# A change to a kernel

A Trainium2 kernel in raw Bass. Each change is traced through the code before it is run; then its result is given, and at the end why.

## The inputs

The reference program's inputs, by name, type and shape:

~~~text
x: float32 [4, 1024, 256]
ctx_768: float32 [4, 64, 192]
mask_BxS2_bk0: bool [4, 64]
L0_attn_W_charge: float32 [1, 256]
L0_attn_b_charge: float32 [1]
L0_attn_W_shell: float32 [64, 256]
L0_attn_b_shell: float32 [64]
L0_attn_omega: float32 [32, 64]
L0_attn_rff_bias: float32 [32]
L0_attn_W_combine: float32 [64, 320]
L0_attn_W_v: float32 [256, 256]
L0_attn_b_v: float32 [256]
L0_attn_W_out: float32 [256, 256]
L0_attn_b_out: float32 [256]
L0_attn_log_temp: float32 []
L0_xattn_W_q: float32 [256, 512]
L0_xattn_W_k: float32 [192, 512]
L0_xattn_W_v: float32 [192, 512]
L0_xattn_W_o: float32 [512, 256]
L0_xattn_b_o: float32 [256]
L0_ffn_Wr: float32 [256, 8]
L0_ffn_br: float32 [8]
L0_ffn_W1: float32 [8, 256, 1024]
L0_ffn_b1: float32 [8, 1024]
L0_ffn_W2: float32 [8, 1024, 256]
L0_ffn_b2: float32 [8, 256]
L1_attn_w_q: float32 [16, 64, 256]
L1_attn_w_k: float32 [16, 64, 256]
L1_attn_w_v: float32 [16, 64, 256]
L1_attn_w_o: float32 [256, 1024]
L1_xattn_Wq: float32 [256, 256]
L1_xattn_bq: float32 [256]
L1_xattn_Wkv: float32 [512, 192]
L1_xattn_bkv: float32 [512]
L1_xattn_Wo: float32 [256, 256]
L1_xattn_bo: float32 [256]
L1_ffn_w_gate: float32 [1024, 256]
L1_ffn_w_up: float32 [1024, 256]
L1_ffn_w_down: float32 [256, 1024]
~~~

## The kernel

This version passes the check below. Parts that the changes do not touch are left out, as marked.

~~~python
from contextlib import ExitStack
import math
import concourse.bass as bass
from concourse import mybir
P = 128
B, T, D = 4, 1024, 256
NT = T // P
DC = D // P
HALF = 512
CTX, CK = 192, 64
SHELL, RFF, ORDERS, COMB = 64, 32, 5, 64
FF = 1024
# ... lines 13 to 16 left out
SD = 64
HP = 8
NPH = 6
NQ = HP // 2
# ... lines 21 to 40 left out
def decoder_kernel(nc, a, out):
    ctx = ExitStack()
    with ctx:
# ... lines 44 to 49 left out
        xn = sb("xn", [P, NT, D])
# ... lines 51 to 116 left out
        S = arena([
# ... lines 118 to 123 left out
            ("s_lqk", [P, HP, 2, DC * P], F32), ("s_lqkh", [P, HP, 2, DC * P], F32R),
            ("s_lv", [P, NQ, DC, 2 * P], F32), ("s_lvh", [P, NQ, DC, 2 * P], F32R), ("s_lsq", [P, NQ, DC, 2 * P], F32)])
# ... lines 126 to 158 left out
        L = arena([
# ... lines 160 to 164 left out
            ("l_w", [P, 2, 2, 2, DC, P], F32R), ("l_wv", [P, 2, DC, 2 * P], F32R), ("l_wo", [P, 2, D], F32)])
# ... lines 166 to 200 left out
        def f32(ap):
            return ap.bitcast(F32)
# ... lines 203 to 645 left out
        def x_pe_kv(pe, cr, b):
            _, wk, wv, _, _, _, _ = cross_w(cr)
            pe.wait_ge(s_ctx, b * 48 + 48)
            for j, w in enumerate((wk, wv)):
# ... lines 650 to 721 left out
        def x_pe(pe, cr, b):
# ... lines 723 to 726 left out
            else:
                pe.wait_ge(*lower(b, ("B", 0, 1)))
# ... lines 729 to 883 left out
                        tok = slice(t * P, (t + 1) * P)
                        last = mm3(pe, o, M["m_hh"][:, f, tok], M["m_hl"][:, f, tok], M["m_w2h"][:, f, :], M["m_w2l"][:, f, :],
                                   f == 0, f == FC - 1)
                    last.then_inc(m_sem["dn"], 1)
        def m_a(s, b):
            for f in range(2):
                if f == 0:
                    s.wait_ge(m_sem["w1a"], b * 16 + 16)
                else:
                    s.wait_ge(m_sem["w1"], b * 48 + 48)
                s.copy(M["m_w1h"][:, :, f * HALF:(f + 1) * HALF], M["m_w1"][:, :, f * HALF:(f + 1) * HALF]).then_inc(m_sem["w1h"], 1)
            s.wait_ge(m_sem["w2"], b * 16 + 16)
            s.copy(M["m_w2h"][:], M["m_w2"][:]).then_inc(m_sem["w2h"], 1)
            for n in range(2 * FC):
                s.wait_ge(m_sem["up"], b * 2 * FC + n + 1)
                if n >= 2:
                    s.wait_ge(m_sem["hl"], b * 2 * FC + n - 1)
                s.activation(M["m_h"][:, n % 2, :], ps[:, n % 4, :], ACT.Relu, bias=M["m_b1"][:, n % FC:n % FC + 1]).then_inc(m_sem["h"], 1)
        def m_v(v, b):
            v.wait_ge(m_sem["mean"], b + 1)
            v.tensor_scalar(M["m_mean"][:], ps[:, 0:2, 0], 1.0 / T, None, ALU.mult).then_inc(m_sem["meanv"], 1)
            v.wait_ge(m_sem["sc"], b + 1)
            v.tensor_tensor(M["m_sc"][:], ps[0:1, 2, 0:EXPERTS], br[:], ALU.add)
            v.drain()
            v.max(M["m_top"][:], M["m_sc"][:])
            v.drain()
            v.max_index(M["m_idx"][:], M["m_top"][:], M["m_sc"][:]).then_inc(m_sem["idx"], 1)
        def m_v_expert(v, b):
            ln_lo(v, b, 2)
            for f in range(2):
                cols = slice(f * HALF, (f + 1) * HALF)
                v.wait_ge(m_sem["w1h"], b * 2 + f + 1)
                v.tensor_tensor(M["m_w1l"][:, :, cols], M["m_w1"][:, :, cols], f32(M["m_w1h"][:, :, cols]), ALU.subtract).then_inc(m_sem["w1l"], 1)
            v.wait_ge(m_sem["w2h"], b + 1)
            v.tensor_tensor(M["m_w2l"][:], M["m_w2"][:], f32(M["m_w2h"][:]), ALU.subtract).then_inc(m_sem["w2l"], 1)
            v.wait_ge(s_xb, b * 4 + 3)
            for n in range(2 * FC):
                v.wait_ge(m_sem["h"], b * 2 * FC + n + 1)
                if n == FC:
                    v.wait_ge(m_sem["dn"], b * NT + 4)
                v.tensor_copy(M["m_hh"][:, n % FC, :], M["m_h"][:, n % 2, :]).then_inc(m_sem["hh"], 1)
                v.wait_ge(m_sem["hh"], b * 2 * FC + n + 1)
                v.tensor_tensor(M["m_hl"][:, n % FC, :], M["m_h"][:, n % 2, :], f32(M["m_hh"][:, n % FC, :]), ALU.subtract).then_inc(m_sem["hl"], 1)
                if n % FC == FC - 1:
                    for t in range(4):
                        k = n // FC * 4 + t
                        v.wait_ge(m_sem["dn"], b * NT + k + 1)
                        v.tensor_tensor(x[:, k, :], x[:, k, :], ps[:, 4 + k % 2, 0:D], ALU.add).then_inc(s_xu, 1)
                        ln_step(v, b, 3, x, k)
        def m_g(g, b):
            g.wait_ge(s_xn, b * (NPH * NT) + 3 * NT)
            g.wait_ge(m_sem["w1"], b * 48 + 48)
            g.tensor_tensor(x[:], x[:], M["m_b2"][:].unsqueeze(1).to_broadcast([P, NT, D]), ALU.add).then_inc(s_xb, 1)
        def m_sp(sp, b):
            sp.wait_ge(m_sem["idx"], b + 1)
            sp.sem_inc(m_sem["seen"], 1)
            e = sp.value_load(M["m_idx"][0:1, 0:1], min_val=0, max_val=EXPERTS - 1)
            sp.dma_start(M["m_w1"][:, :, 0:HALF], a["m_w1"][bass.ds(e, 1), :, 0:HALF].rearrange("o (c p) f -> p (o c) f", p=P)).then_inc(m_sem["w1a"], 16)
            sp.dma_start(M["m_w1"][:, :, HALF:FF], a["m_w1"][bass.ds(e, 1), :, HALF:FF].rearrange("o (c p) f -> p (o c) f", p=P)).then_inc(m_sem["w1"], 16)
            sp.dma_start(M["m_b1"][:], a["m_b1"][bass.ds(e, 1)].rearrange("o p f -> p (o f)")).then_inc(m_sem["w1"], 16)
            sp.dma_start(M["m_b2"][:], a["m_b2"][bass.ds(e, 1)].to_broadcast([P, D])).then_inc(m_sem["w1"], 16)
            sp.dma_start(M["m_w2"][:], a["m_w2"][bass.ds(e, 1)].rearrange("o (c p) f -> p (o c) f", p=P)).then_inc(m_sem["w2"], 16)
        ORDER = (7, 0, 6, 1, 5, 2, 4, 3)
        SLOT = tuple(ORDER.index(i) for i in range(NT))
        bl1 = [(h, i) for h in range(2) for i in ORDER]
        NB1 = len(bl1)
        NB = NB1 * HP
        l_sem = {k: sem(f"l_{k}") for k in (
            "w0", "w1", "wv", "wod",
            "made", "upper", "lower", "dup0", "dup1",
            "score", "max", "exp", "rc",
            "hi", "lo", "pt0", "pt1", "pt2", "pt3", "pv",
            "o", "wo", "zero")}
        q_ = l_sem
        def own(h):
            return (slice(0, 64), slice(64, 128)) if h == 0 else (slice(64, 128), slice(0, 64))
        def halves(hf):
            return slice(hf * HALF, (hf + 1) * HALF)
        CONTEXT = {0: ("C", 0, 0), 4: ("M", 0, 0), 5: ("M", 0, 1), 6: ("M", 1, 0), 7: ("M", 1, 1),
                   8: ("U", 0, 0), 9: ("U", 0, 1), 10: ("U", 0, 2), 11: ("U", 0, 3), 12: ("B", 0, 0), 13: ("B", 0, 1)}
# ... lines 964 to 980 stand in the diff
        LAST_BANK = {("T", HP - 1, 0): 7, ("T", HP - 1, 1): 6}
        order_of_tasks = list(FIRST_BANK) + [t for j in range(HP) for k in range(NB1) for t in [l_tasks(j, k)] if t] + list(LAST_BANK)
        in_bank5 = [t for t in order_of_tasks if t not in LAST_BANK]
        def counted(kinds):
            return {t: n + 1 for n, t in enumerate(t for t in order_of_tasks if t[0] in kinds)}
        N_MADE, N_UPPER, N_LOWER = counted("KQVTOCMUB"), counted("KQVTMUB"), counted("KQVOCMUB")
        def made(b, t):
            return q_["made"], b * len(N_MADE) + N_MADE[t]
        def upper(b, t):
            return q_["upper"], b * len(N_UPPER) + N_UPPER[t]
        def lower(b, t):
            return q_["lower"], b * len(N_LOWER) + N_LOWER[t]
        def l_bank(t):
            return {**FIRST_BANK, **LAST_BANK}.get(t, 5)
        def l_ring(k):
            return (k // 2) % 2
        def l_banks(k):
            first = 2 * l_ring(k) if k % 2 == 0 else 4
            return ps[:, first:first + 2 - k % 2, :].rearrange("p a b -> p (a b)")
        def l_numer(k):
            return (L["l_pb"] if k % 2 == 0 else L["l_ps"])[:, l_ring(k), :]
        def l_parts(k):
            return (L["l_phb"] if k % 2 == 0 else L["l_phs"])[:, l_ring(k), :]
        def l_turned(k):
            return (L["l_ptb"] if k % 2 == 0 else L["l_pts"])[:, l_ring(k), :, :]
        l_oT = xin[:].rearrange("p (n t) d -> p n (t d)", n=2)
        l_o = xn[:].rearrange("p t d -> p (t d)")[:, 0:T].rearrange("p (s e) -> p s e", e=P)
        l_kC = xn[:].rearrange("p t d -> p (t d)")[:, T:2 * T].rearrange("p (c w) -> p c w", c=2)
        l_bias = X2["e_b2"]
        l_x = xn[:].rearrange("p t d -> p (t d)")[:, T:2 * T].bitcast(F32R)
        def turned(b, g):
            return q_[f"pt{g % 4}"], (b * (NB // 4) + g // 4 + 1) * 16
        def l_make(pe, b, t):
            kind, n, g = t
# ... lines 1015 to 1027 stand in the diff
                        last = mm3(pe, bank[:, u * 2 * P:(u + 1) * 2 * P], xTh[:, c, tok], xTl[:, c, tok],
                                   L["l_wv"][:, 0, c, :], L["l_wv"][:, 1, c, :], c == 0, c == DC - 1)
            elif kind == "T":
                pe.wait_ge(q_["o"], b * 4 * HP + 4 * n + 4)
                for u in range(4):
                    last = pe.transpose(bank[:, u * P:(u + 1) * P], l_o[:, SLOT[4 * g + u], :], idf[:])
            elif kind == "C":
                pe.wait_ge(s_ctx, b * 48 + 48)
                for m, w in enumerate((x1_wk, x1_wv)):
                    for c in range(2):
                        o = bank[:, (2 * m + c) * CK:(2 * m + c + 1) * CK]
                        pe.matmul(o, w[:, 0, c * P:(c + 1) * P], ctxT[:, 0, :], start=True, stop=False)
                        last = pe.matmul(o, w[0:64, 1, c * P:(c + 1) * P], ctxT[0:64, 1, :], start=False, stop=True)
            elif kind == "M":
                pe.wait_ge(*lower(b, ("C", 0, 0)))
                last = pe.matmul(bank, x1_wq[:, g, n * P:(n + 1) * P], l_kC[:, g, :], start=True, stop=True)
            elif kind == "U":
                for u in range(2):
                    m = 2 * g + u
                    c, off = 2 * m // 8, 2 * m % 8 * CK
                    last = pe.matmul(bank[:, u * D:(u + 1) * D], X1["c_vC"][:, c, off:off + P], x1_wo[:, c, :], start=True, stop=True)
            elif kind == "B":
                last = pe.matmul(bank, x1_bqb[:, g, :], l_kC[:, g, :], start=True, stop=True)
            else:
                if g == 0:
                    pe.wait_ge(q_["wod"], (b * NQ + n + 1) * 16)
                    pe.wait_ge(*upper(b, ("T", 2 * n + 1, 1)))
                for u in range(2):
                    tok = slice((2 * g + u) * P, (2 * g + u + 1) * P)
                    for m in range(2):
                        last = pe.matmul(bank[:, u * D:(u + 1) * D], l_oT[:, m, tok], L["l_wo"][:, m, :], start=m == 0, stop=m == 1)
            return last
        def l_score(pe, b, g):
            j, k = g // NB1, g % NB1
            h, i = bl1[k]
            n = (i + 1) * P
            if i == NT - 1:
                pe.wait_ge(*lower(b, ("Q", j, 1)))
                pe.wait_ge(q_[f"dup{h}"], (b * HP + j + 1) * 32)
            if k % 2 == 0 and g >= 4:
                pe.wait_ge(q_["exp"], b * NB + g - 3)
            if k % 2 == 1 and g >= 2:
                pe.wait_ge(q_["exp"], b * NB + g - 1)
            if g == 0:
                pe.wait_ge(q_["zero"], b * 4 + 4)
                pe.wait_ge(*lower(b, ("V", 0, 1)))
            s = l_banks(k)
            q = L["l_q"][:, j % 2, h, i * P:(i + 1) * P]
            for c0 in range(0, n, HALF):
                c1 = min(n, c0 + HALF)
                pe.matmul(s[:, c0:c1], q, L["l_k1"][:, h, c0:c1], start=True, stop=False)
                pe.matmul(s[:, c0:c1], q, L["l_k2"][:, j % 2, h, c0:c1], start=False, stop=c1 < n)
            pe.matmul(s[:, n - P:n], idb[:], causal[:], start=False, stop=True).then_inc(q_["score"], 1)
        def l_pv(pe, b, g):
            j, k = g // NB1, g % NB1
            h, i = bl1[k]
            if k == 0 and j % 2 == 0:
                pe.wait_ge(*lower(b, ("V", j // 2, 3)))
            if k % 4 == 0 and g >= 8:
                pe.wait_ge(q_["o"], b * 4 * HP + g // 4 - 1)
            pe.wait_ge(*turned(b, g))
            o = ps[:, 6 + k // 4 % 2, (k % 4) * SD:(k % 4 + 1) * SD]
            cols = slice((j % 2) * P + h * SD, (j % 2) * P + (h + 1) * SD)
            products = [(0, 0), (0, 1), (1, 0)]
            for m in range(i + 1):
                for n, (pp, vv) in enumerate(products):
                    last = pe.matmul(o, l_turned(k)[:, pp * (i + 1) + m, :], L["l_v"][:, (j // 2) % 2, vv, m, cols],
                                     start=m == 0 and n == 0, stop=m == i and n == len(products) - 1)
            last.then_inc(q_["pv"], 1)
        def l_pe(pe, b):
            pe.wait_ge(s_lo, ln_done(b, 3))
            for t in FIRST_BANK:
                l_make(pe, b, t).then_inc(q_["made"], 1)
            for g in range(AHEAD):
                l_score(pe, b, g)
            for g in range(NB):
                if g + AHEAD < NB:
                    l_score(pe, b, g + AHEAD)
                t = l_tasks(g // NB1, g % NB1)
                if t:
                    before = in_bank5[in_bank5.index(t) - 1]
                    if before[0] == "T":
                        pe.wait_ge(*upper(b, before))
                    else:
                        pe.wait_ge(*lower(b, before))
                    l_make(pe, b, t).then_inc(q_["made"], 1)
                l_pv(pe, b, g)
        def l_pe_end(pe, b):
            for t in LAST_BANK:
                l_make(pe, b, t).then_inc(q_["made"], 1)
            pe.wait_ge(q_["wod"], (b * NQ + NQ) * 16)
            pe.wait_ge(*upper(b, ("T", HP - 1, 1)))
            for g in range(4):
# ... lines 1121 to 1123 left out
                for u in range(2):
                    tok = slice((2 * g + u) * P, (2 * g + u + 1) * P)
                    for m in range(2):
                        last = pe.matmul(bank[:, u * D:(u + 1) * D], l_oT[:, m, tok], L["l_wo"][:, m, :], start=m == 0, stop=m == 1)
                last.then_inc(q_["wo"], 1)
        def l_exp(s, b, g):
            j, k = g // NB1, g % NB1
            h, i = bl1[k]
            n = (i + 1) * P
            s.wait_ge(q_["max"], b * NB + g + 1)
            if g >= 4:
                s.wait_ge(q_["lo"], b * NB + g - 3)
            if g >= NB1 and k % 4 == 0:
                s.wait_ge(q_["rc"], b * 4 * HP + (g - NB1) // 4 + 1)
            s.activation(l_numer(k)[:, 0:n], l_banks(k)[:, 0:n], ACT.Exp, bias=nmax[:, k % 4:k % 4 + 1],
                         accum_out=lsum[:, h, k % NT:k % NT + 1]).then_inc(q_["exp"], 1)
        def l_make_upper(s, b, t):
            kind, n, g = t
            bank = ps[:, l_bank(t), :]
            s.wait_ge(*made(b, t))
            if kind == "K":
                if n >= 1 and g == 0:
                    s.wait_ge(q_["dup0"], (b * HP + n) * 32)
                    s.wait_ge(q_["dup1"], (b * HP + n) * 32)
                last = s.copy(l_x[:, halves(g)], bank)
            elif kind == "Q":
                for h in range(2):
                    mine, _ = own(h)
                    last = s.activation(L["l_q"][mine, n % 2, h, halves(g)], bank[mine, :], ACT.Copy, scale=0.125)
            elif kind == "M":
                last = s.activation(X1["c_mh"][:, n, halves(g)], bank, ACT.Copy, scale=0.25)
            elif kind == "U":
                last = s.copy(X1["c_uh"][:, 2 * g:2 * g + 2, :].rearrange("p j d -> p (j d)"), bank)
            elif kind == "B":
                s.activation(l_bias[:, halves(g)], bank, ACT.Copy, scale=0.25)
                s.drain()
                last = s.activation(bank, bank, ACT.Copy, scale=rowd[:, 1:2])
            elif kind == "V":
                last = s.copy(L["l_v"][:, n % 2, 0, 2 * g:2 * g + 2, :].rearrange("p t e -> p (t e)"), bank)
            else:
                last = s.copy(l_oT[:, n % 2, halves(g)], bank)
            last.then_inc(q_["upper"], 1)
        def l_a(s, b):
            for t in FIRST_BANK:
                l_make_upper(s, b, t)
            for g in range(AHEAD - 1):
                l_exp(s, b, g)
            for g in range(NB):
                if g + AHEAD - 1 < NB:
                    l_exp(s, b, g + AHEAD - 1)
                t = l_tasks(g // NB1, g % NB1)
                if t and t[0] not in "OC":
                    l_make_upper(s, b, t)
            for t in LAST_BANK:
                l_make_upper(s, b, t)
        def l_max(v, b, g):
            k = g % NB1
            n = (bl1[k][1] + 1) * P
            v.wait_ge(q_["score"], b * NB + g + 1)
            v.tensor_reduce(nmax[:, k % 4:k % 4 + 1], l_banks(k)[:, 0:n], AX.X, ALU.max, negate=True).then_inc(q_["max"], 1)
        def l_lower(v, b, g):
            k = g % NB1
            n = (bl1[k][1] + 1) * P
            v.wait_ge(q_["hi"], b * NB + g + 1)
            v.tensor_tensor(l_parts(k)[:, n:2 * n], l_numer(k)[:, 0:n], l_parts(k)[:, 0:n], ALU.subtract).then_inc(q_["lo"], 1)
        def l_finish(v, b, f):
            j, h, half = f // 4, f // 2 % 2, f % 2
            four = slice(4 * half, 4 * half + 4)
            v.wait_ge(q_["exp"], b * NB + 4 * f + 4)
            v.reciprocal(recs[:, h, four], lsum[:, h, four]).then_inc(q_["rc"], 1)
            v.wait_ge(q_["rc"], b * 4 * HP + f + 1)
            v.wait_ge(q_["pv"], b * NB + 4 * f + 4)
            if f % 4 == 0 and j >= 1:
                v.wait_ge(*made(b, ("T", j - 1, 1)))
            v.tensor_tensor(l_o[:, four, h * SD:(h + 1) * SD], ps[:, 6 + half, 0:4 * SD].rearrange("p (i d) -> p i d", d=SD),
                            recs[:, h, four].unsqueeze(2).to_broadcast([P, 4, SD]), ALU.mult).then_inc(q_["o"], 1)
        def l_make_lower(v, b, t):
            kind, n, g = t
            bank = ps[:, l_bank(t), :]
            if kind == "O":
                v.wait_ge(*made(b, t))
                two = x[:, 2 * g:2 * g + 2, :].rearrange("p t d -> p (t d)")
                v.scalar_tensor_tensor(out=two, in0=bank, scalar=vsc[:, 1:2], in1=two, op0=ALU.mult, op1=ALU.add).then_inc(q_["lower"], 1)
                return
            if kind == "C":
                v.wait_ge(*made(b, t))
                for c in range(2):
# ... lines 1211 to 1216 stand in the diff
                                               blk1[:].unsqueeze(2).to_broadcast([P, 8, CK]), ALU.mult)
                last.then_inc(q_["lower"], 1)
                return
            v.wait_ge(*upper(b, t))
            if kind == "M":
                last = v.scalar_tensor_tensor(out=X1["c_ml"][:, n, halves(g)], in0=bank, scalar=0.25, in1=f32(X1["c_mh"][:, n, halves(g)]),
                                              op0=ALU.mult, op1=ALU.subtract)
            elif kind == "U":
                two = slice(2 * g, 2 * g + 2)
                last = v.tensor_tensor(X1["c_ul"][:, two, :].rearrange("p j d -> p (j d)"), bank,
                                       f32(X1["c_uh"][:, two, :]).rearrange("p j d -> p (j d)"), ALU.subtract)
            elif kind == "B":
                last = v.scalar_tensor_tensor(out=l_bias[:, halves(g)], in0=f32(l_bias[:, halves(g)]), scalar=rowd[:, 0:1], in1=bank,
                                              op0=ALU.mult, op1=ALU.add)
            elif kind == "K":
                for h in range(2):
                    mine, _ = own(h)
                    last = v.tensor_tensor(L["l_k2"][mine, n % 2, h, halves(g)], bank[mine, :], f32(l_x[mine, halves(g)]), ALU.subtract)
            elif kind == "Q":
                for h in range(2):
                    mine, other = own(h)
                    last = v.scalar_tensor_tensor(out=L["l_q"][other, n % 2, h, halves(g)], in0=bank[mine, :], scalar=0.125,
                                                  in1=f32(L["l_q"][mine, n % 2, h, halves(g)]), op0=ALU.mult, op1=ALU.subtract)
            else:
                last = v.tensor_tensor(L["l_v"][:, n % 2, 1, 2 * g:2 * g + 2, :].rearrange("p t e -> p (t e)"), bank,
                                       L["l_v"][:, n % 2, 0, 2 * g:2 * g + 2, :].rearrange("p t e -> p (t e)"), ALU.subtract)
            last.then_inc(q_["lower"], 1)
        def l_v(v, b):
            for t in FIRST_BANK:
                l_make_lower(v, b, t)
            for g in range(AHEAD):
                l_max(v, b, g)
                if g >= 2:
                    l_lower(v, b, g - 2)
            for g in range(NB):
                if g + AHEAD < NB:
                    l_max(v, b, g + AHEAD)
                t = l_tasks(g // NB1, g % NB1)
                if t and t[0] != "T":
                    l_make_lower(v, b, t)
                if g + AHEAD - 2 < NB:
                    l_lower(v, b, g + AHEAD - 2)
                if g % 4 == 0 and g:
                    l_finish(v, b, g // 4 - 1)
            l_finish(v, b, 4 * HP - 1)
        def l_v_end(v, b):
            for t in range(NT):
                v.wait_ge(q_["wo"], b * 4 + t // 2 + 1)
                v.scalar_tensor_tensor(out=x[:, t, :], in0=ps[:, 7 - (t // 2) % 2, (t % 2) * D:(t % 2 + 1) * D], scalar=vsc[:, 1:2],
                                       in1=x[:, t, :], op0=ALU.mult, op1=ALU.add).then_inc(s_xu, 1)
                ln_step(v, b, 4, x, t)
            v.sem_inc(s_used, 1)
        def l_g(g, b):
            g.wait_ge(s_xn, b * (NPH * NT) + 4 * NT)
            for n in range(2):
                for h in range(2):
                    _, other = own(h)
                    g.tensor_tensor(L["l_k2"][other, n, h, :], decay[other, :], decay[other, :], ALU.subtract).then_inc(q_["zero"], 1)
                    g.wait_ge(q_["zero"], b * 4 + 2 * n + h + 1)
            for n in range(NB):
                k = n % NB1
                cols = (bl1[k][1] + 1) * P
                g.wait_ge(q_["exp"], b * NB + n + 1)
                g.sem_inc(m_sem["seen"], 1)
                if n >= 4:
                    g.wait_ge(*turned(b, n - 4))
                    g.sem_inc(m_sem["seen"], 1)
                g.tensor_copy(l_parts(k)[:, 0:cols], l_numer(k)[:, 0:cols]).then_inc(q_["hi"], 1)
        def l_flip(sp, b, g):
            k = g % NB1
            i = bl1[k][1]
            sp.wait_ge(q_["lo"], b * NB + g + 1)
            if g >= 4:
                sp.wait_ge(q_["pv"], b * NB + g - 3)
            sp.dma_start_transpose(l_turned(k)[:, 0:2 * (i + 1), :], l_parts(k)[:, 0:2 * (i + 1) * P]).then_inc(q_[f"pt{g % 4}"], 16)
        def l_dup(sp, b, j, h):
            mine, _ = own(h)
            sp.wait_ge(*upper(b, ("K", j, 1)))
            if j >= 1:
# ... lines 1296 to 1312 stand in the diff
            for g in range(4):
                l_flip(sp, b, g)
            for g in range(NB):
# ... lines 1316 to 1332 stand in the diff
        def psb(bank):
            return ps[:, bank, :].bitcast(BF16)
        def g_pe(pe, b, more):
            def turn_x(g):
                pe.wait_ge(g_sem["xq"], b * 2 + g + 1)
                o = psb(6 + g)
                for c in range(DC):
                    for t in range(4):
                        last = pe.transpose(o[:, c * HALF + t * P:c * HALF + (t + 1) * P], G["g_xq"][:, 4 * g + t, c * P:(c + 1) * P], idb[:])
                last.then_inc(g_sem["tp"], 1)
            def updown(t):
                tok = slice(t * P, (t + 1) * P)
                for m, w in ((0, wg_q), (1, wu_q)):
                    if t >= 1:
                        pe.wait_ge(g_sem["si" if m == 0 else "gh"], b * NT + t)
                    for n in range(2):
                        for c in range(DC):
                            last = pe.matmul(ps[:, 2 * m + n, :], G["g_xT"][:, c, tok], w[:, c, n * HALF:(n + 1) * HALF],
                                             start=c == 0, stop=c == DC - 1)
                    last.then_inc(g_sem["gt" if m == 0 else "up"], 1)
            def turn(t):
                pe.wait_ge(g_sem["hq"], b * NT + t + 1)
                if t >= 1:
                    pe.wait_ge(g_sem["hT"], b * NT + t)
                for f in range(FC):
                    last = pe.transpose(psb(4)[:, f * P:(f + 1) * P], G["g_hq"][:, t % 2, f * P:(f + 1) * P], idb[:])
                last.then_inc(g_sem["ht"], 1)
            def down(t):
                pe.wait_ge(g_sem["hT"], b * NT + t + 1)
                if t >= 1:
                    pe.wait_ge(s_xu, b * (NPH * NT) + 5 * NT + t)
                for f in range(FC):
                    last = pe.matmul(ps[:, 5, 0:D], G["g_hT"][:, t % 2, f * P:(f + 1) * P], wd_q[:, f, :], start=f == 0, stop=f == FC - 1)
                last.then_inc(g_sem["dn"], 1)
            if more:
                pe.wait_ge(C1.s["sm"], b * NT + NT)
                x_pe_kv(pe, C0, b + 1)
            turn_x(0)
            pe.wait_ge(g_sem["xT"], b * 2 + 1)
            if more:
                pe.wait_ge(C0.s["kvT"], (b + 1) * 2 + 2)
            updown(0)
            turn_x(1)
            updown(1)
            pe.wait_ge(g_sem["xT"], b * 2 + 2)
            for t in range(NT):
                if t + 2 < NT:
                    updown(t + 2)
                turn(t)
                if more and t < NT - 1:
                    if t == 6:
                        pe.wait_ge(g_sem["gh"], b * NT + NT)
                    f_pe(pe, b + 1, t)
                down(t)
                if more and t == NT - 1:
                    pe.wait_ge(s_xu, b * (NPH * NT) + NPH * NT)
                    f_pe(pe, b + 1, t)
            if more:
                f_pe(pe, b + 1, NT)
        def g_v(v, b, more):
            for g in range(2):
                four = slice(4 * g, 4 * g + 4)
                v.drain()
                v.tensor_reduce(G["g_amx"][:, four], xn[:, four, :], AX.X, ALU.max, apply_absolute_value=True)
                v.drain()
                v.tensor_scalar(G["g_inv"][:, four], G["g_amx"][:, four], EPS, 1.0 / 127.0, ALU.max, ALU.mult)
                v.drain()
                v.reciprocal(G["g_s"][:, four], G["g_inv"][:, four])
                v.tensor_scalar(G["g_ig"][:, four], G["g_inv"][:, four], wsc[:, 0:1], None, ALU.mult)
                v.tensor_scalar(G["g_iu"][:, four], G["g_inv"][:, four], wsc[:, 1:2], None, ALU.mult)
                v.drain()
                for t in range(4 * g, 4 * g + 4):
                    v.tensor_scalar(G["g_t"][:, t, :], xn[:, t, :], G["g_s"][:, t:t + 1], MAGIC, ALU.mult, ALU.add)
                v.drain()
                v.tensor_scalar(G["g_xq"][:, four, :], G["g_t"][:, four, :], MAGIC, 127.0, ALU.subtract, ALU.min).then_inc(g_sem["xq"], 1)
            def hidden(t):
                v.wait_ge(g_sem["up"], b * NT + t + 1)
                v.wait_ge(g_sem["si"], b * NT + t + 1)
                if t >= 2:
                    v.wait_ge(g_sem["gr"], b * NT + t - 1)
# ... lines 1413 to 1494 left out
        split_loads = [(S["s_lqk"][:], a["l_wqk"]), (S["s_lv"][:], a["l_wv"])]
# ... lines 1496 to 1527 left out
        def setup_split_sp(sp):
            def store(where, part, made_of):
                sp.dma_start(where[:, part].rearrange("p n e -> p (n e)"), made_of).then_inc(s_ws, 16)
            sp.wait_ge(s_la, 1)
            store(a["l_wqk_s"], 0, f32(S["s_lqkh"][:]).rearrange("p h m e -> p (h m e)"))
            sp.wait_ge(s_lg, 2)
            store(a["l_wqk_s"], 1, S["s_lqk"][:].rearrange("p h m e -> p (h m e)"))
            sp.wait_ge(s_lv, 2)
            store(a["l_wv_s"], 0, f32(S["s_lvh"][:]).rearrange("p q c e -> p (q c e)"))
            store(a["l_wv_s"], 1, S["s_lv"][:].rearrange("p q c e -> p (q c e)"))
# ... lines 1538 to 1760 left out
def kernel(**inputs):
# ... lines 1762 to 1770 left out
    qk = np.stack([i["L1_attn_" + n].reshape(HP, 2 * SD, DC, P) for n in ("w_q", "w_k")])
    wv = i["L1_attn_w_v"].reshape(NQ, 4 * SD, DC, P)
    arrays = {
# ... lines 1774 to 1797 left out
        "l_wqk": c(qk.transpose(4, 1, 0, 3, 2)).reshape(P, HP, 2, DC * P),
        "l_wv": c(wv.transpose(3, 0, 2, 1)),
        "l_wo": c(i["L1_attn_w_o"].T).reshape(HP, P, D),
# ... lines 1801 to 1814 left out
    aps = {k: nc.dram_tensor(f"in_{k}", v.shape, mybir.dt.from_np(v.dtype), kind="ExternalInput").ap() for k, v in arrays.items()}
    aps["l_wqk_s"] = nc.dram_tensor("l_wqk_s", (P, 2, HP, 2 * DC * P), F32, kind="Internal").ap()
    aps["l_wv_s"] = nc.dram_tensor("l_wv_s", (P, 2, NQ, DC * 2 * P), F32, kind="Internal").ap()
# ... lines 1818 to 1821 left out
~~~

## The check

Each version is built for the chip and then run in the instruction-level simulator with its race detector on. The run must end, and the outputs must be finite and agree with the reference within bounds. A version can fail by a data race, a semaphore race, a deadlock, NaN or inf, wrong values, a read of memory that it has not written, or a refusal by the build. The simulator fills memory that was never written with NaN and refuses most reads of bytes that still belong to an earlier tile.

## Change 1, to the kernel above

~~~diff
--- before.py
+++ after.py
@@ -964,17 +964,17 @@
         def l_tasks(j, k):
             if j == HP - 1 and k in CONTEXT:
                 return CONTEXT[k]
-            if k in (0, 1):
-                return ("K", j + 1, k) if j + 1 < HP else None
+            if k in (0, 4):
+                return ("K", j + 1, k // 4) if j + 1 < HP else None
             if k in (2, 3):
                 return ("T", j - 1, k - 2) if j >= 1 else None
-            if k in (4, 5):
-                return ("Q", j + 1, k - 4) if j + 1 < HP else None
-            if k in (7, 9, 11, 13):
+            if k in (6, 8):
+                return ("Q", j + 1, k // 2 - 3) if j + 1 < HP else None
+            if k in (10, 12, 14, 15):
                 if j % 2 == 0 and j >= 2:
-                    return "O", j // 2 - 1, (k - 7) // 2
+                    return "O", j // 2 - 1, (10, 12, 14, 15).index(k)
                 if j % 2 == 1 and j + 1 < HP:
-                    return "V", (j + 1) // 2, (k - 7) // 2
+                    return "V", (j + 1) // 2, (10, 12, 14, 15).index(k)
             return None
         FIRST_BANK = {("K", 0, 0): 2, ("K", 0, 1): 3, ("Q", 0, 0): 4, ("Q", 0, 1): 7,
                       ("V", 0, 0): 0, ("V", 0, 1): 1, ("V", 0, 2): 6, ("V", 0, 3): 5}
@@ -1015,13 +1015,13 @@
             bank = ps[:, l_bank(t), :]
             if kind in "KQ":
                 if kind == "K" and g == 0:
-                    pe.wait_ge(q_[f"w{n % 2}"], (b * NQ + n // 2 + 1) * 16)
+                    pe.wait_ge(q_[f"w{n % 2}"], (b * NQ + n // 2 + 1) * 64)
                 m = "QK".index(kind)
                 for c in range(DC):
                     last = mm3(pe, bank, L["l_w"][:, n % 2, 0, m, c, :], L["l_w"][:, n % 2, 1, m, c, :], xTh[:, c, halves(g)], xTl[:, c, halves(g)], c == 0, c == DC - 1)
             elif kind == "V":
                 if g == 0:
-                    pe.wait_ge(q_["wv"], (b * NQ + n + 1) * 16)
+                    pe.wait_ge(q_["wv"], (b * NQ + n + 1) * 32)
                 for u in range(2):
                     tok = slice((2 * g + u) * P, (2 * g + u + 1) * P)
                     for c in range(DC):
@@ -1211,6 +1211,7 @@
                     v.tensor_scalar(X1["c_kT"][:, c, :], bank[:, c * CK:(c + 1) * CK], x1_bk[:, c:c + 1], None, ALU.add)
                     v.tensor_scalar(X1["c_vT"][:, c, :], bank[:, (2 + c) * CK:(3 + c) * CK], x1_bv[:, c:c + 1], None, ALU.add)
                 v.drain()
+                v.wait_ge(q_["dup1"], (b * HP + HP) * 32)
                 for src, dst in ((X1["c_kT"], l_kC), (X1["c_vT"], X1["c_vC"])):
                     for c in range(2):
                         last = v.tensor_tensor(dst[:, c, :].rearrange("p (h k) -> p h k", k=CK), src[:, c, :].unsqueeze(1).to_broadcast([P, 8, CK]),
@@ -1296,17 +1297,21 @@
                 sp.wait_ge(q_["score"], b * NB + (j - 1) * NB1 + (h + 1) * NT)
             for o in (slice(0, 64), slice(64, 128)):
                 sp.dma_start(f32(L["l_k1"][o, h, :]), f32(l_x[mine, :])).then_inc(q_[f"dup{h}"], 16)
-        def l_load_w(sp, b, j):
-            sp.dma_start(f32(L["l_w"][:, j % 2]).rearrange("p l m c e -> p l (m c e)"), a["l_wqk_s"][:, :, j, :]).then_inc(q_[f"w{j % 2}"], 16)
-        def l_load_wv(sp, b, q):
-            sp.dma_start(f32(L["l_wv"][:]).rearrange("p l c e -> p l (c e)"), a["l_wv_s"][:, :, q, :]).then_inc(q_["wv"], 16)
+        def l_load_w(sp, b, j, part):
+            l, m = part // 2, part % 2
+            sp.dma_start(f32(L["l_w"][:, j % 2, l, m]).rearrange("p c e -> p (c e)"),
+                         a["l_wqk_s"][:, l, j, m * DC * P:(m + 1) * DC * P]).then_inc(q_[f"w{j % 2}"], 16)
+        def l_load_wv(sp, b, q, l):
+            sp.dma_start(f32(L["l_wv"][:, l]).rearrange("p c e -> p (c e)"), a["l_wv_s"][:, l, q, :]).then_inc(q_["wv"], 16)
         def l_load_wo(sp, b, q):
             sp.dma_start(L["l_wo"][:], a["l_wo"][2 * q:2 * q + 2].rearrange("m p d -> p m d")).then_inc(q_["wod"], 16)
         def l_sp(sp, b):
             sp.wait_ge(s_xu, b * (NPH * NT) + 2 * NT)
             for j in range(2):
-                l_load_w(sp, b, j)
-            l_load_wv(sp, b, 0)
+                for part in range(4):
+                    l_load_w(sp, b, j, part)
+            for l in range(2):
+                l_load_wv(sp, b, 0, l)
             l_load_wo(sp, b, 0)
             for h in range(2):
                 l_dup(sp, b, 0, h)
@@ -1316,17 +1321,19 @@
                 j, k = g // NB1, g % NB1
                 if g + 4 < NB:
                     l_flip(sp, b, g + 4)
-                if j + 1 < HP and k == 4:
+                if j + 1 < HP and k == 6:
                     l_dup(sp, b, j + 1, 0)
-                if j + 1 < HP and k == 10:
+                if j + 1 < HP and k == 11:
                     l_dup(sp, b, j + 1, 1)
-                if j + 2 < HP and k == 2:
-                    sp.wait_ge(*lower(b, ("Q", j + 1 - 1, 1)))
-                    l_load_w(sp, b, j + 2)
-                if j % 2 == 0 and j + 2 < HP and k == 2:
-                    sp.wait_ge(*lower(b, ("V", j // 2, 3)))
-                    l_load_wv(sp, b, j // 2 + 1)
-                if j % 2 == 1 and j >= 3 and k == 2:
+                if j + 2 < HP and k in (2, 5, 8, 13):
+                    if k == 2:
+                        sp.wait_ge(*lower(b, ("Q", j, 1)))
+                    l_load_w(sp, b, j + 2, (2, 5, 8, 13).index(k))
+                if j % 2 == 0 and j + 2 < HP and k in (7, 10):
+                    if k == 7:
+                        sp.wait_ge(*lower(b, ("V", j // 2, 3)))
+                    l_load_wv(sp, b, j // 2 + 1, (7, 10).index(k))
+                if j % 2 == 1 and j >= 3 and k == 9:
                     sp.wait_ge(*lower(b, ("O", j // 2 - 1, 3)))
                     l_load_wo(sp, b, j // 2)
         g_sem = {k: sem(f"g_{k}") for k in ("xq", "tp", "xT", "gt", "up", "si", "gh", "hq", "ht", "hT", "dn", "hs", "gr")}
~~~

### Trace

1. The hunks in order.
 - `l_tasks`: K moves to k=0,4, Q to k=6,8, V and O to k=10,12,14,15. PSUM bank 5, counters made/upper/lower.
 - `l_make`: thresholds on w0/w1 go from 16 to 64, and on wv from 16 to 32 per load.
 - `l_make_lower`, kind C: new vector wait on dup1.
 - `l_load_w`, `l_load_wv`: one DMA becomes four and two; the prologue of `l_sp` follows.
 - `l_sp` loop: dup0 at k=6, dup1 at k=11, w parts at k=2,5,8,13, wv parts at k=7,10, wo at k=9.

2. Task table. Is each task produced once, with a valid g? K gives k//4 = 0,1; Q gives 6//2-3=0 and 8//2-3=1; the index gives 0..3. Head 0 has K1, Q1. Head 1 adds T0 at 2,3 and V1. Head 2 adds T1 and O0; head 6 has K7, Q7, T5, O2. Head 7 has T6 at k=2,3, which are not keys of `CONTEXT`, plus the context tasks. `counted` and `in_bank5` are built from the same function, so every threshold follows the new order. Every engine walks g in that order. Closed.

3. Bank 5. Each task's producer waits for `before` by lower, or upper for T. Kinds O and C have a lower count, so the chain still holds. K(1,0) waits V(0,3), and T(0,0) at g=18 waits K(2,0).

4. Weight parts. `L["l_w"][:, j % 2, l, m]` is [P, DC, P], flattened to 256 columns; the source `a["l_wqk_s"][:, l, j, m*256:(m+1)*256]` is [P, 256], and the store wrote h, m, e in that order. Parts 0..3 cover (l,m) = (0,0),(0,1),(1,0),(1,1). `L["l_wv"][:, l]` is [P, 2, 256] against 512 columns. Shapes and bytes agree, fp32 on both sides.

5. Counts. w0 gets 4×16=64 for head 0 and the PE waits (0+0+1)*64. Head 2 brings 128, and n//2+1=2 asks 128. Batch 1 starts at NQ*64=256, and four even heads give 256. wv: 2×16=32, four loads per batch, matching `(b*NQ+n+1)*32`. Could a later load fill an earlier threshold? The load for j+2 follows `lower(Q, j, 1)`, produced after the PE met the earlier 64. For wv, `lower(V, j//2, 3)` does the same. No mixing.

6. Overwrite of weights. Slot j%2 is last read by Q(j,1), waited on at k=2. Parts at 5, 8, 13 come later on the same SP stream. l_wv for q=1 is written after lower V(0,3); V2 at j=2,k=7 after V(1,3), which is made at j=1,k=15. wo(1) at j=3,k=9 follows lower O(0,3) from j=2,k=15. Each has its wait.

7. Can the last part come too late? K(j+2,0) is at iteration 16(j+1). Part 3 is issued in SP iteration 16j+13 after `l_flip(16j+17)`, which needs lo of 16j+17 and pv of 16j+13. The PE has finished pv 16j+15 by then. `l_lower(v, b, 16j+17)` runs in vector iteration 16j+19-AHEAD, after that iteration's `l_make_lower`. If AHEAD is 3 this is iteration 16j+16, behind the K task, and a cycle forms; at 4 or more it is iteration 16j+15 or earlier. The definition of AHEAD is left out. A bound from the other side: score 16(j+1) is issued in PE iteration 16(j+1)-AHEAD and waits lower Q(j+1,1), now made at k=8, so AHEAD must be at most 7. Both bounds leave 4 to 7; the printed lines do not settle it.

8. What do the printed lines suggest? The passing code at C writes `l_kC`, the bytes of `l_x`, with no wait on dup1 for head 7, which the PE observes only at score 120. Some order must have stood there. If later completions of the SP queue counted, the vector engine at g=112 has lower of 109+AHEAD, hence hi of that index and turned of 105+AHEAD. The old dup1 sat before flip 111, so AHEAD 6 would cover it; the new one sits before flip 112 and would not, matching the added wait. This is an inference, since the Trainium skill (DMA: Bandwidth & Descriptors) tells authors to order DMAs by their completion semaphores. It does point to a depth inside 4..7.

9. The new wait. dup1 gets two DMAs of 16 per head, 8 heads, so `(b*HP+HP)*32` is the exact full count after head 7's dup. No later dup1 of the batch exists. It is issued in SP iteration 107, after flip 111 (lo 111, pv 107), upper K(7,1) from g=100, and score count 112. Vector lower 111 is in iteration 113-AHEAD, below 112. Score 111 is in PE iteration 111-AHEAD. None needs the vector engine beyond g=112, so no cycle. dup0 also reads `l_x`: the PE has issued score 112, which waited dup0 of head 7, before making C, and C's made count reaches the vector engine. Ordered.

10. dup positions. dup0 at k=6 waits upper K(j+1,1), made at k=4, and score 16j+8; dup1 at k=11 waits score 16j+16, already implied by flip 16j+15's lo. l_k1[h] is thus free. K(j+2,0) upper waits both dups, issued by SP iteration 16j+11; lower 16j+15 comes in vector iteration 16j+17-AHEAD, early enough. Score 16(j+1)+8 needs dup1 in PE iteration 16(j+1)+8-AHEAD, later still.

11. V and O later. V(n,3) at k=15 is needed by pv of the next even head at k=0, after it in PE order. l_v[n%2] was last read by head j-2, which the PE finished. O(n,3) at k=15 reads l_oT before T(j,0) at head j+1, k=2, whose made count the scalar engine awaits. Scalar iteration 14 runs exp 16j+13+AHEAD first; the last rc count waited for by then is that of finish 4j or 4j+1, reached in vector iterations k=4 or 8. No cycle for depths 4 to 7.

12. Transposes and plain loads share the SP stream. The Trainium skill (the same DMA page) states that a transpose next to ordinary DMAs needs nothing; all transposes come from SP.

13. Weighing. Counts, shapes and overwrites close. The riskiest new access is the vector write of `l_kC` over bytes dup1 still reads, closed by `v.wait_ge(q_["dup1"], (b * HP + HP) * 32)`. The remaining exposure is a deadlock if AHEAD falls outside 4..7, which the unseen constant decides. The forecast is a pass.

Verdict before the run: it passes the check (chance of passing: 80 in 100).

### Result

The version passed the check. It also gave the right result on a Trainium2 chip.

## Why change 1 passed

A near version failed with a data race:

~~~text
RaceCondition: Single-core race (core 0)
WRITE(xn) without proper synchronization with prior op READ(xn) that updates l_dup1 to 256, but this WRITE only waited on l_dup1 >= 224. The prior op is SDMA packets on HWDGE queue of SP (qSPDynamicHW) engines 0,1,2,3,4,5,6,7,8,9,10,11,12,13,14,15 (#233 on engine 0).
Prior Instruction I-580 :  SP DMACopy out=[dt.float32@l_k1_set+132096:[[2048, 64], [1, 1024]]] in=[dt.float32@xn_set+132096:[[2048, 64], [1, 1024]]] queue=qSPDynamicHW mode=Copy oob_is_err=True cce_op=AluOpType.bypass single_packet=False ant_dge_precooked=False  update:S[l_dup1]+=16
[cut]
~~~

From that version to this one:

~~~diff
--- before.py
+++ after.py
@@ -1212,4 +1212,5 @@
                     v.tensor_scalar(X1["c_vT"][:, c, :], bank[:, (2 + c) * CK:(3 + c) * CK], x1_bv[:, c:c + 1], None, ALU.add)
                 v.drain()
+                v.wait_ge(q_["dup1"], (b * HP + HP) * 32)
                 for src, dst in ((X1["c_kT"], l_kC), (X1["c_vT"], X1["c_vC"])):
                     for c in range(2):
~~~

The easiest place to break is kind C in `l_make_lower`. It writes `l_kC`, columns `T:2 * T` of `xn`, the same bytes as `l_x`, from which `l_dup` of head 7 copies.

The added `v.wait_ge(q_["dup1"], (b * HP + HP) * 32)` asks for 256 in batch 0, the count after head 7's two dup1 copies. Without that line the simulator reports WRITE(xn) against READ(xn) by an SP copy into `l_k1`, with only 224 waited on. That number is the `(b * HP + n) * 32` of K(7,0). Score 120 does wait for 256, but C is made at g=112 and the message shows that this wait did not cover it.

The passing kernel had no such line. There dup1 stood at k == 10, before flip 111, and the PE meets `turned(b, 111)` in pv 111 before it makes C. Now dup1 stands at k == 11, after flip 111. That this flip was the old cover is likely, not shown by a message. It rests on order within the SP queue, while the skill page on DMA says completion is not FIFO and only the full semaphore count proves landing.

The deciding rule comes from that page and the message: wait for the full count of the DMA that still reads the bytes. The split weight loads carry matching thresholds: 64 for the four parts of `l_load_w` and 32 for the two of `l_load_wv`.

The trace in hindsight. The forecast was right. Step 9 decided it: it found the full count of 256 and showed that the new wait adds no cycle.

The recounts agree: bank-5 order, 64 and 32 per load, 112 scores before dup1 of head 7, and a vector iteration of 16j+19-AHEAD for lo 16j+17.

Steps 7, 8, 11 and 13 rested on the unprinted `AHEAD`; the pass settles that no deadlock arises, which fits 4 to 7. Step 8 guessed at the old cover through the vector engine. The near version's race confirms that the added wait is needed. It does not confirm that guess, and pv 111's wait on the PE gives the same cover for any depth.

To carry over. When a DMA that reads a reused buffer is issued later in its queue, check whether the next writer of those bytes waits for that DMA's own full semaphore count, and not for an earlier count or a neighbouring transfer.
